# A change to a kernel

A Trainium2 kernel in raw Bass. Each change is traced through the code before it is run; then its result is given, and at the end why.

## The inputs

From the reference program:

~~~python
kernel_name = 'mk_adaln_ffn_d2_seqx_r4_9d24b6'
~~~

The reference program's inputs, by name, type and shape:

~~~text
x: float32 [128, 64, 1024]
itok_B_0_15: int32 [128]
itok_B_6_15: int32 [128]
L0_cond_weights: float32 [16, 64, 64]
L0_ffn_Wq: float32 [64, 1024]
L0_ffn_Wr: float32 [48, 64]
L0_ffn_aux_keys: float32 [256, 64]
L0_ffn_aux_values: float32 [256, 1024]
L0_ffn_Wvd: float32 [64, 1024]
L0_ffn_Wvu: float32 [1024, 64]
L0_ffn_Wu1: float32 [256, 1024]
L0_ffn_bu1: float32 [256]
L0_ffn_Wu2: float32 [1, 256]
L0_ffn_bu2: float32 [1]
L0_ffn_gate_w1: float32 []
L0_ffn_gate_bias: float32 []
L0_ffn_log_rel: float32 [256]
L1_cond_base_weight: float32 [1024, 1024]
L1_cond_base_bias: float32 [1024]
L1_cond_lora_A_w: float32 [32, 16, 1024]
L1_cond_lora_B_w: float32 [32, 1024, 16]
L1_ffn_W_base: float32 [1024, 1024]
L1_ffn_b_base: float32 [1024]
L1_ffn_enc0: float32 [32, 1024]
L1_ffn_enc1: float32 [8, 1024]
L1_ffn_coefs0: float32 [3, 1024, 32]
L1_ffn_coefs1: float32 [3, 1024, 8]
L1_ffn_mask0: bool [3, 1024, 32]
L1_ffn_mask1: bool [3, 1024, 8]
~~~

## The kernel

This version passes the check below. Parts that the changes do not touch are left out, as marked.

~~~python
from contextlib import ExitStack
import numpy as np
import concourse.bass as bass
from concourse import mybir
F32 = mybir.dt.float32
F32R = mybir.dt.float32r
I32 = mybir.dt.int32
U8 = mybir.dt.uint8
ALU = mybir.AluOpType
ACT = mybir.ActivationFunctionType
AX = mybir.AxisListType
P = 128
BATCH, CH, HID = 128, 64, 1024
NT = BATCH * CH // P
KC = HID // P
HALF = HID // 2
NCOND = 16
NLORA, RANK = 32, 16
NUNC = HID // 4
BOT = 64
RDIM = 48
NSLOT = 256
RENC = 40
# ... lines 24 to 28 left out
LBLK = NLORA * RANK // P
# ... lines 30 to 33 left out
VSLOTS = 5
PER = 5
TANH_C = 0.7978845608028654
def f(ap):
    return ap.bitcast(F32)
def product3(pe, out, a_hi, a_lo, b_hi, b_lo, start, stop, skip=False):
    pe.matmul(out, a_hi, b_hi, start=start, stop=False, skip_group_check=skip)
    pe.matmul(out, a_hi, b_lo, start=False, stop=False, skip_group_check=skip)
    return pe.matmul(out, a_lo, b_hi, start=False, stop=stop, skip_group_check=skip)
# ... lines 43 to 48 left out
def build(nc, t):
    with ExitStack() as top:
        def sem(name):
            return top.enter_context(nc.semaphore(name))
        def tile(stack, name, shape, dt=F32, side="left"):
            return stack.enter_context(nc.sbuf_tensor(name, shape, dt, side=side))
        t["w_kinds"] = nc.dram_tensor("w_kinds", (NCOND, CH, 4, CH), F32, kind="Internal").ap()
        t["wa_split"] = nc.dram_tensor("wa_split", (NLORA, P, 2, RANK), F32, kind="Internal").ap()
        t["bk_hi"] = nc.dram_tensor("bk_hi", (NLORA * RANK, HID), F32, kind="Internal").ap()
        t["bk_lo"] = nc.dram_tensor("bk_lo", (NLORA * RANK, HID), F32, kind="Internal").ap()
        pair = [top.enter_context(nc.psum_tensor(f"pair{n}", [P, HID], F32)) for n in range(4)]
# ... lines 60 to 74 left out
        with ExitStack() as folding:
# ... lines 76 to 81 left out
            v["x_loaded"] = [sem(f"v_x_loaded{r}") for r in range(VSLOTS)]
            v["w_loaded"] = [sem(f"v_w_loaded{r}") for r in range(VSLOTS)]
# ... lines 84 to 86 left out
            f_ = {"blk_raw": tile(folding, "blk_raw", [P, KC, P]), "bb": tile(folding, "bb", [P, KC])}
# ... lines 88 to 92 left out
            f_["m_hi"] = tile(top, "m_hi", [P, KC, HID], F32R, side="right")
            f_["m_lo"] = tile(top, "m_lo", [P, KC, HID], F32R, side="right")
# ... lines 95 to 123 left out
def var_load(sp, t, g, v, n, slot):
    x_off = sp.snap(n * (P * HID)) if not isinstance(n, int) else n * P * HID
    used = sp.snap(n - (VSLOTS - 1)) if not isinstance(n, int) else n - (VSLOTS - 1)
    ids = [sp.value_load(g["cond_ids"][:, bass.ds(n * 2 + b, 1)], min_val=0, max_val=NCOND - 1)
           for b in range(2)]
    offs = [sp.snap(i * (CH * 4 * CH)) for i in ids]
    if known_positive(used):
        sp.wait_ge(v["v_lo_ready"], used)
    sp.dma_start(v["v_x"][:, slot, :], bass.AP(t["x"].tensor, x_off, [[HID, P], [1, HID]])
                 ).then_inc(v["x_loaded"][slot], 16)
    if known_positive(used):
        sp.wait_ge(v["v_mm_done"], used)
    for b in range(2):
        src = bass.AP(t["w_kinds"].tensor, offs[b], [[4 * CH, CH], [CH, 2], [1, CH]])
        sp.dma_start(f(v["v_w"][b * CH:(b + 1) * CH, slot, :, b * CH:(b + 1) * CH]), src
                     ).then_inc(v["w_loaded"][slot], 16)
def var_hi(act, v, n, slot, s, turn):
    act.wait_ge(v["x_loaded"][slot], turn * 16)
    if known_positive(n - 1):
        act.wait_ge(v["v_mm_done"], n - 1)
    act.copy(v["v_hi"][:, s, :], v["v_x"][:, slot, :]).then_inc(v["v_hi_ready"], 1)
def var_lo(pool, v, n, slot, s):
    ready = n + 1 if isinstance(n, int) else pool.snap(n + 1)
    pool.wait_ge(v["v_hi_ready"], ready)
    pool.tensor_tensor(v["v_lo"][:, s, :], v["v_x"][:, slot, :], f(v["v_hi"][:, s, :]),
                       ALU.subtract).then_inc(v["v_lo_ready"], 1)
def var_mm(pe, v, n, slot, s, turn):
    pe.wait_ge(v["v_lo_ready"], n + 1)
    pe.wait_ge(v["w_loaded"][slot], turn * 32)
    if known_positive(n - 1):
        pe.wait_ge(v["v_bn_done"], n - 1)
    w_hi, w_lo = v["v_w"][:, slot, 0, :], v["v_w"][:, slot, 1, :]
    out = v["psum"][s]
    for h in range(2):
        c = slice(h * HALF, (h + 1) * HALF)
        last = product3(pe, out[:, c], w_hi, w_lo, v["v_hi"][:, s, c], v["v_lo"][:, s, c], True, True)
    last.then_inc(v["v_mm_done"], 1)
def var_stats(dve, spacer, g, v, n, s):
    dve.wait_ge(v["v_mm_done"], n + 1)
    if known_positive(n - 1):
        dve.wait_ge(v["v_aggr_done"], n - 1)
    dve.bn_stats(g["v_stats"][:, s, 0:6], v["psum"][s][:, 0:HALF])
    dve.bn_stats(g["v_stats"][:, s, 6:12], v["psum"][s][:, HALF:HID]).then_inc(v["v_bn_done"], 1)
    if known_positive(n - 1):
        dve.wait_ge(v["v_var_ready"], n - 1)
    wait_apart(dve, spacer, v["v_bn_done"], n + 1)
    dve.bn_aggr(g["v_mv"][:, s, :], g["v_stats"][:, s, :]).then_inc(v["v_aggr_done"], 1)
    dve.wait_ge(v["v_aggr_done"], n + 1)
    dve.tensor_copy(g["var"][:, bass.ds(n, 1)], g["v_mv"][:, s, 1:2]).then_inc(v["v_var_ready"], 1)
LEFT, RIGHT = slice(0, HALF), slice(HALF, HID)
def setup_stage(nc, t, g, v, f_, pair, sem, tile, folding):
    with ExitStack() as passing:
        fourier = tile(passing, "fourier", [P, KC, HID])
        kf = tile(passing, "kf", [P, KC, HID])
    k_hi = f_["k_hi"] = tile(folding, "k_hi", [P, KC, HID], F32R)
    k_lo = f_["k_lo"] = tile(folding, "k_lo", [P, KC, HID], F32R)
# ... lines 180 to 182 left out
    f_["blk_hi"] = tile(folding, "blk_hi", [P, 2, KC, P], F32R)
# ... lines 184 to 186 left out
    f_["blk_lo"] = tile(folding, "blk_lo", [P, 2, KC, P], F32R)
    with ExitStack() as early:
        enc = tile(early, "enc", [RENC, HID], F32, "right")
        enc_lo = tile(early, "enc_lo", [RENC, HID], F32R, "right")
        enc_hi = tile(early, "enc_hi", [RENC, HID], F32R, "right")
        cs_hi = tile(early, "cs_hi", [RENC, HID], F32R, "right")
        cs_lo = tile(early, "cs_lo", [RENC, HID], F32R, "right")
        w_kinds = tile(early, "w_kinds_sb", [CH, NCOND, 4, CH], F32R, "right")
    names = ("w_in enc_in coefs_in w_plus_ready w_hi_ready w_kinds_ready enc_hi_ready enc_cs_split "
             "wsum_ready cs_mm_done cs_hi_ready s_chain wvu_in wvu_hi_ready").split()
# ... lines 197 to 204 stand in the diff
                         ).then_inc(done[k], 16)
# ... lines 206 to 211 stand in the diff
        load_two(fourier, "fourier", 1, fourier_in)
        load_rows(0)
        load_two(fourier, "fourier", 2, fourier_in)
        load_rows(1)
        load_two(fourier, "fourier", 3, fourier_in)
# ... lines 217 to 243 stand in the diff
        act.dma_start(g["cond_ids"][:], t["cond_ids"]).then_inc(g["ids_in"], 16)
        act.dma_start(enc[:], t["enc"]).then_inc(s["enc_in"], 16)
        act.wait_ge(s["w_in"], 16)
        act.copy(w_kinds[:, :, 0, :], w_raw[:]).then_inc(s["w_hi_ready"], 1)
        act.wait_ge(s["w_plus_ready"], 1)
# ... lines 249 to 273 stand in the diff
            pool.tensor_tensor(k_lo[:, k, RIGHT], kf[:, k, RIGHT], f(k_hi[:, k, RIGHT]), ALU.subtract
                               ).then_inc(f_["k_right"], 1)
# ... lines 276 to 287 stand in the diff
            pe.wait_ge(fourier_in[k // 2], 16)
            for c in (LEFT, RIGHT):
                last = pe.matmul(cs_ps[0:RENC, c], coefs[:, 0, k * RENC:(k + 1) * RENC],
                                 fourier[:, k, c], start=(k == 0), stop=(k == KC - 1))
# ... lines 292 to 316 stand in the diff
        def link(ins):
            chain[0] += 1
            ins.then_inc(s["s_chain"], 1)
            dve.wait_ge(s["s_chain"], chain[0])
# ... lines 321 to 330 left out
        dve.tensor_tensor(w_plus[:], w_raw[:], id_b, ALU.add).then_inc(s["w_plus_ready"], 1)
        dve.wait_ge(s["w_hi_ready"], 2)
        dve.tensor_tensor(w_kinds[:, :, 3, :], w_plus[:], f(w_kinds[:, :, 2, :]), ALU.subtract
                          ).then_inc(s["w_kinds_ready"], 1)
        dve.wait_ge(s["enc_hi_ready"], 1)
# ... lines 336 to 368 stand in the diff
def fold_stage(nc, t, g, v, f_, pair, sem, tile):
    blk_raw, blk_hi, blk_lo = f_["blk_raw"], f_["blk_hi"], f_["blk_lo"]
    k_hi, k_lo, m_hi, m_lo = f_["k_hi"], f_["k_lo"], f_["m_hi"], f_["m_lo"]
    bk_hi, bk_lo = m_hi[:, KC - 1, :], m_lo[:, KC - 1, :]
    s = f_
    zpair = pair[2:4]
    NB = LBLK + KC
# ... lines 376 to 379 left out
    def sync(sp):
        def load_block(b):
            split, off = sp.snap(b), sp.snap(b * (P * HID))
            sp.wait_ge(s["blo_ready"], split)
# ... lines 384 to 393 stand in the diff
                if q == 2:
                    load_block(b + 2)
        for q in range(PER):
            row_load(NB - 1, q)
    def scalar(act):
        def block_hi(b, i):
            act.wait_ge(s["raw_loaded"], b * 16 + 16)
            act.copy(blk_hi[:, i], blk_raw[:]).then_inc(s["bhi_ready"], 1)
        def row_hi(b, q, i):
            var_hi(act, v, tile_of(b, q), q, (i + q) % 2, turn_of(b, q))
        def one(b, i, evac, last=False, old_rows=False):
            row_hi(b, 1, i)
            if old_rows:
                store(b - 1)
            row_hi(b, 2, i)
            if not last:
                block_hi(b + 1, 1 - i)
            row_hi(b, 3, i)
            row_hi(b, 4, i)
            if not last:
                row_hi(b + 1, 0, 1 - i)
            act.wait_ge(s["blk_done"], b + 1)
            evac(zpair[i])
        def evac_m(b):
            def go(z):
                act.copy(m_hi[:, bass.ds(b - LBLK, 1), :].rearrange("p a n -> p (a n)"), z[:]
                         ).then_inc(s["evac_hi_ready"], 1)
# ... lines 421 to 437 stand in the diff
            one(b, 0, evac_m(b))
            one(b + 1, 1, evac_m(b + 1))
        one(NB - 2, 0, evac_m(NB - 2))
        act.wait_ge(s["bk_stored"], 32 * LBLK)
        one(NB - 1, 1, evac_m(NB - 1), last=True)
    def gpsimd(pool):
        def row_lo(b, q, i):
            var_lo(pool, v, tile_of(b, q), q, (i + q) % 2)
        def split(b, i):
            ready = b + 1 if isinstance(b, int) else pool.snap(b + 1)
            pool.wait_ge(s["bhi_ready"], ready)
            pool.tensor_tensor(blk_lo[:, i], blk_raw[:], f(blk_hi[:, i]), ALU.subtract
                               ).then_inc(s["blo_ready"], 1)
        def one(b, i, last=False):
            row_lo(b, 1, i)
            row_lo(b, 2, i)
            if not last:
                split(b + 1, 1 - i)
            row_lo(b, 3, i)
# ... lines 457 to 464 stand in the diff
        one(NB - 2, 0)
        one(NB - 1, 1, last=True)
    def tensor(pe):
        units = [(k, h) for k in range(KC) for h in range(2)]
        cuts = (0, 3, 6, 9, 12, 16)
        def one(b, i, identity=False):
            pe.wait_ge(s["blo_ready"], b + 1)
            pe.wait_ge(s["banks_free"], b + 1)
            z = zpair[i]
# ... lines 474 to 482 stand in the diff
                if q == PER - 1:
                    if identity:
                        d = z[:, bass.ds((b - LBLK) * P, P)]
                        last = pe.matmul(d, g["ident_r"][:], g["ident_r"][:], start=False, stop=True,
# ... lines 487 to 493 stand in the diff
            one(b, 0, identity=True)
            one(b + 1, 1, identity=True)
    def vector(dve):
        spacer = g["spacer"][:]
# ... lines 498 to 526 stand in the diff
    b = {}
    with ExitStack() as passing:
        la_raw = tile(passing, "la_raw", [P, 2, 2, NLORA * RANK])
    for name, shape, dt in (
# ... lines 531 to 552 left out
    def wu_raw():
        return b["out_sb"][:].rearrange("p a (g c) -> p (a g) c", c=KC * GRP)
    def wq_raw(half):
        return b[("probs", "logits")[half]][:].rearrange("p (g c) -> p g c", c=KC * GRP)
    def lora_groups(p, part):
        return b["narrow"][:, A_GROUP[p]:A_GROUP[p] + 2, part].rearrange("p g k r -> p g (k r)")
    def wu_groups(part):
        return b["narrow"][:, 2:2 + NUG, part].rearrange("p g k r -> p g (k r)")
    def wq_groups(half, part):
        first = 2 + NUG + half * (NQG // 2)
        return b["narrow"][:, first:first + NQG // 2, part].rearrange("p g k r -> p g (k r)")
# ... lines 564 to 571 left out
    pm_ps = pair[1]
    pa_ps = pair[2][:, 0:HALF]
    mix_ps = pair[2][:, HALF:HID]
    score_ps = pair[3][:, 0:HALF]
    misc_ps = pair[3][:, HALF:HID]
    av_t = b["out_sb"][:].rearrange("p a (k n) -> p (a k) n", n=NSLOT)
    keys, wr, wtw = b["dot"], b["th"][0:RDIM, 0:2 * BOT], b["penalty"][0:BOT, 0:2 * BOT]
# ... lines 579 to 581 left out
    wa_split = b["pm_lo"][:].rearrange("p (l s r) -> p l s r", s=2, r=RANK)
# ... lines 583 to 587 left out
    moved = [sem(f"out_slot_moved{p}") for p in range(2)]
# ... lines 589 to 603 left out
    def sync(sp):
        def load_x(i, p):
            off = sp.snap(i * (P * HID)) if not isinstance(i, int) else i * P * HID
            split = sp.snap(i - 1) if not isinstance(i, int) else i - 1
            lora = [sp.value_load(g["lora_ids"][:, bass.ds(i * 2 + n, 1)], min_val=0,
                                  max_val=NLORA - 1) for n in range(2)]
# ... lines 610 to 621 left out
        def load_conditions(i, p):
            used = sp.snap(i - 1) if not isinstance(i, int) else i - 1
            cond = [sp.value_load(g["cond_ids"][:, bass.ds(i * 2 + n, 1)], min_val=0,
                                  max_val=NCOND - 1) for n in range(2)]
# ... lines 626 to 631 left out
                             bass.AP(t["w_kinds"].tensor, w_off[n], [[4 * CH, CH], [CH, 4], [1, CH]])
                             ).then_inc(loaded["bd"][p], 16)
        def load_adapters(i, p):
            lora = [sp.value_load(g["lora_ids"][:, bass.ds(i * 2 + n, 1)], min_val=0,
                                  max_val=NLORA - 1) for n in range(2)]
# ... lines 637 to 639 left out
            for n in range(2):
                sp.dma_start(f(b["wa"][:, p, :, n, :]),
                             bass.AP(t["wa_split"].tensor, wa_off[n], [[2 * RANK, P], [RANK, 2], [1, RANK]])
                             ).then_inc(done, 16)
                bk_h = bass.AP(t["bk_hi"].tensor, bk_off[n], [[HID, RANK], [1, HID]])
                bk_l = bass.AP(t["bk_lo"].tensor, bk_off[n], [[HID, RANK], [1, HID]])
                for base, dst, src in ((BOT, "rhs_b", bk_h), (BOT + 2 * RANK, "rhs_b", bk_h),
                                       (0, "rhs_c", bk_l)):
                    r0 = base + n * RANK
                    sp.dma_start(f(b[dst][r0:r0 + RANK, p, :]), src).then_inc(done, 16)
# ... lines 650 to 652 left out
        def store(j, p):
            off = sp.snap(j * (P * HID)) if not isinstance(j, int) else j * P * HID
            ready = sp.snap(j + 1) if not isinstance(j, int) else j + 1
            sp.wait_ge(s["out_ready"], ready)
            sp.dma_start(bass.AP(t["out"].tensor, off, [[HID, P], [1, HID]]), b["out_sb"][:, p, :]
                         ).then_inc(moved[p], 16)
        sp.wait_ge(v["v_mm_done"], NT)
        sp.wait_ge(g["base_in"], 64)
        load_lora_a(0)
        load_lora_a(1)
        load_x(0, 0)
        for p in range(2):
            sp.dma_start(b["out_sb"][:, p, :], t["wu1_t"][:, p, :]).then_inc(moved[p], 16)
        sp.dma_start(wr, t["wr"]).then_inc(s["router_in"], 16)
        sp.dma_start(keys[:], t["keys_t"]).then_inc(s["router_in"], 16)
        sp.dma_start(logrel, t["log_rel"]).then_inc(s["router_in"], 16)
        sp.dma_start(b["probs"][:], t["wq_t"][:, 0:NSLOT]).then_inc(s["wq_in"], 16)
        sp.dma_start(b["logits"][:], t["wq_t"][:, NSLOT:]).then_inc(s["wq_in"], 16)
# ... lines 671 to 675 left out
        sp.wait_ge(s["cleared"], 1)
# ... lines 677 to 684 left out
        for row, src in ((BOT, logrel_hi), (BOT + 1, logrel_lo)):
# ... lines 686 to 690 left out
        sp.wait_ge(s["wa_ready"], 1)
# ... lines 692 to 695 left out
        sp.wait_ge(s["const_cleared"], 1)
        sp.wait_ge(f_["bk_stored"], 32 * LBLK)
# ... lines 698 to 714 left out
        for p in range(2):
            sp.wait_ge(moved[p], 16 * (NT // 2 + 1))
# ... lines 717 to 730 left out
    def scalar(act):
        def split_x(i, p):
# ... lines 733 to 736 left out
            act.copy(b["xt_hi"][:, p, :], b["xt"][:, p, :]).then_inc(s["xhi_ready"], 1)
        def a_high(i):
            act.wait_ge(a_in[i % 2], 16 * (i // 2 + 1))
            if i > 1:
# ... lines 741 to 765 stand in the diff
        act.wait_ge(s["logrel_placed"], 64)
        def step(n, p):
            if has_old(n):
                act.wait_ge(s["s1b_done"], n)
                act.copy(b["pm_hi"][:, 0:HALF], pm_ps[:, 0:HALF]).then_inc(s["pm_hi0_ready"], 1)
                act.copy(b["pm_hi"][:, HALF:], pm_ps[:, HALF:]).then_inc(s["pm_hi1_ready"], 1)
                act.wait_ge(s["ut_done"], n)
                act.copy(b["lhs_a"][:], misc_ps[:, 0:P])
                act.copy(b["lhs_b"][0:BOT, :], misc_ps[0:BOT, 0:P]).then_inc(s["ut_ready"], 1)
            if has_new(n):
                act.wait_ge(s["s1a_done"], n + 1)
                act.copy(b["pa_hi"][:, p, :], pa_ps[:, 0:PAW]).then_inc(s["pa_hi_ready"], 1)
            if not isinstance(n, int) or n + 1 < NT:
                split_x(n + 1, 1 - p)
            if has_old(n):
                act.wait_ge(s["out_done"], n)
                act.wait_ge(moved[1 - p], arrived(n - 1, 1 - p, 16))
                act.copy(b["out_sb"][:, 1 - p, :], out_ps[:]).then_inc(s["out_ready"], 1)
            if has_new(n):
                act.wait_ge(s["qt_done"], n + 1)
                act.copy(b["q_a"][:], misc_ps[:, 0:P])
                act.copy(b["q_b"][0:BOT, :], misc_ps[0:BOT, 0:P]).then_inc(s["qt_ready"], 1)
# ... lines 788 to 802 left out
                act.activation(c1(UNC), c1(LTANH), ACT.Identity, scale=1.25,
                               bias=g["norm_var"][:, bass.ds(n, 1)]).then_inc(s["unc_ready"], 1)
# ... lines 805 to 807 left out
                act.wait_ge(s["et_done"], n + 1)
                act.copy(b["e_t"][:].rearrange("p c n -> p (c n)"), misc_ps[:, P:3 * P]
                         ).then_inc(s["et_ready"], 1)
        steps(act, step)
# ... lines 812 to 817 stand in the diff
            pool.tensor_tensor(lora_groups(p, 1), b["a_raw"][:, p], f(lora_groups(p, 0)), ALU.subtract)
            pool.tensor_tensor(b["xt_lo"][:, p, :], b["xt"][:, p, :], f(b["xt_hi"][:, p, :]),
                               ALU.subtract).then_inc(s["xlo_ready"], 1)
# ... lines 821 to 825 left out
    def tensor(pe):
        def v_chunks(ks):
            for k in ks:
                pe.wait_ge(f_["banks_free"], LBLK + k + 3)
                if k == 0:
                    pe.wait_ge(v["v_bn_done"], NT - 1)
                    pe.wait_ge(g["wvu_split"], 1)
                for h in range(2):
                    c = slice(h * HALF, (h + 1) * HALF)
                    last = product3(pe, out_ps[:, c], g["wvu_hi"][:, k, :], g["wvu_lo"][:, k, :],
                                    m_hi[:, k, c], m_lo[:, k, c], k == 0, k == KC - 1)
            if ks[-1] == KC - 1:
                last.then_inc(s["v_mm_ready"], 1)
        def wa_chunks(i):
            pe.wait_ge(s["a_split"], i + 1)
            if i == 0:
                pe.wait_ge(f_["banks_free"], LBLK + KC + 2)
            for j in range(2):
                k = 2 * i + j
# ... lines 845 to 873 stand in the diff
            for c in range(2):
                for k in range(KC):
                    last = pe.matmul(out_ps[:, c * BOT:(c + 1) * BOT], av_t[:, k, c * P:(c + 1) * P],
# ... lines 877 to 879 left out
        pe.wait_ge(s["cleared"], 1)
        def step(n, p):
# ... lines 882 to 886 left out
            for k in range(KC):
# ... lines 888 to 903 left out
                if k == 4:
                    pe.wait_ge(s["u_split"], n)
                    pe.transpose(misc_ps[:, 0:P], f(b["u_sb"][:]), g["ident"][:]).then_inc(s["ut_done"], 1)
# ... lines 907 to 931 left out
            if has_new(n):
# ... lines 933 to 941 left out
                if not has_old(n):
                    pe.wait_ge(s["const_placed"], 1)
# ... lines 944 to 981 left out
    def vector(dve):
        spacer = g["spacer"][:]
        chain = [0]
        def link(ins):
            chain[0] += 1
            ins.then_inc(s["m_chain"], 1)
            dve.wait_ge(s["m_chain"], chain[0])
        def a_low(i):
            dve.wait_ge(s["a_hi_ready"], i + 1)
# ... lines 991 to 996 stand in the diff
        dve.wait_ge(s["lvu_ready"], 1)
        link(dve.tensor_scalar(b["lv_d"][:], b["lv_u"][:], -1.0, None, ALU.add))
        link(dve.tensor_scalar(b["lv_is1"][:], b["lv_d"][:], 0.0, None, ALU.is_equal))
# ... lines 1000 to 1002 left out
        link(dve.tensor_tensor(b["lv_num"][:], b["lv_ln"][:], b["lv_is1"][:], ALU.add))
        link(dve.tensor_tensor(b["lv_num"][:], b["lv_num"][:], b["lv_d"][:], ALU.mult))
        link(dve.tensor_tensor(b["lv_log"][:], b["lv_num"][:], var, ALU.mult))
# ... lines 1006 to 1025 stand in the diff
        dve.wait_ge(s["router_mm_done"], 2)
        dve.tensor_scalar(router[0][:], score_ps[:, 2 * BOT:2 * BOT + NSLOT], float(RDIM) ** -0.5, None, ALU.mult)
        link(dve.tensor_scalar(router[1][:], keys[:], float(BOT) ** -0.5, None, ALU.mult))
        halves = [slice(h * NSLOT, (h + 1) * NSLOT) for h in range(2)]
        dve.tensor_copy(b["router_a"][:, halves[0]], router[0][:])
        link(dve.tensor_copy(b["router_a"][:, halves[1]], router[1][:]))
        for h in range(2):
# ... lines 1033 to 1048 stand in the diff
        dve.wait_ge(s["va_ready"], 1)
        for p in range(2):
            last = dve.tensor_tensor(b["rhs_b"][0:BOT, p, :], out_ps[0:BOT, :],
                                     f(b["rhs_a"][0:BOT, :]), ALU.subtract)
        last.then_inc(s["vb_ready"], 1)
        dve.wait_ge(s["mean_done"], 1)
        link(dve.tensor_scalar(b["mean"][:, 1:2], mix_ps[:, 0:1], 1.0 / (NT * P), 1e-6, ALU.mult, ALU.add))
        link(dve.reciprocal(b["mean"][:, 2:3], b["mean"][:, 1:2]))
# ... lines 1057 to 1062 stand in the diff
                dve.tensor_tensor(b["pm_lo"][:, 0:HALF], pm_ps[:, 0:HALF], f(b["pm_hi"][:, 0:HALF]),
                                  ALU.subtract)
                u_ps = misc_ps[:, 3 * P:3 * P + BOT]
                dve.wait_ge(s["u_done"], n)
# ... lines 1067 to 1070 left out
                dve.scalar_tensor_tensor(b["u_sb"][:, BOT:], u_ps, c1(SCALE), f(b["u_sb"][:, 0:BOT]),
                                         ALU.mult, ALU.subtract).then_inc(s["u_split"], 1)
                dve.wait_ge(s["pm_hi1_ready"], n)
                dve.tensor_tensor(b["pm_lo"][:, HALF:], pm_ps[:, HALF:], f(b["pm_hi"][:, HALF:]),
                                  ALU.subtract).then_inc(s["pm_lo1_ready"], 1)
# ... lines 1076 to 1079 left out
                dve.tensor_copy(b["lhs_c"][0:2 * RANK, :], b["hm"][:]).then_inc(s["hhi_ready"], 1)
                dve.tensor_copy(b["lhs_b"][BOT:BOT + 2 * RANK, :], b["hm"][:])
                dve.wait_ge(s["hhi_ready"], n)
                dve.tensor_tensor(b["lhs_b"][BOT + 2 * RANK:, :], b["hm"][:], f(b["lhs_c"][0:2 * RANK, :]),
                                  ALU.subtract).then_inc(s["h_ready"], 1)
            if has_new(n):
                dve.wait_ge(s["pa_hi_ready"], n + 1)
                dve.tensor_tensor(b["pa_lo"][:, p, :], pa_ps[:, 0:PAW], f(b["pa_hi"][:, p, :]),
                                  ALU.subtract).then_inc(s["pa_lo_ready"], 1)
                q_ps = mix_ps[:, NUNC:NUNC + BOT]
                dve.wait_ge(s["mixq_done"], n + 1)
                dve.tensor_copy(b["query"][:, 0:BOT], q_ps).then_inc(s["q_hi_ready"], 1)
# ... lines 1092 to 1099 left out
                wait_apart(dve, spacer, s["score_done"], n + 1)
                dve.max(b["top8"][:], score_ps[:, 0:NSLOT]).then_inc(s["top8_ready"], 1)
                wait_apart(dve, spacer, s["top8_ready"], n + 1)
# ... lines 1103 to 1107 left out
                wait_apart(dve, spacer, s["penalty_ready"], n + 1)
# ... lines 1109 to 1133 left out
                dve.tensor_scalar(c1(GATE), c1(GTANH), 0.5, 0.5, ALU.mult, ALU.add).then_inc(s["gate_ready"], 1)
# ... lines 1135 to 1139 left out
                dve.tensor_tensor(c1(SCALE), c1(GATED), c1(RSUM), ALU.mult).then_inc(s["scale_ready"], 1)
# ... lines 1141 to 1146 left out
    return {"sp": sync, "act": scalar, "pool": gpsimd, "pe": tensor, "dve": vector}
# ... lines 1148 to 1218 left out
~~~

## The check

Each version is built for the chip and then run in the instruction-level simulator with its race detector on. The run must end, and the outputs must be finite and agree with the reference within bounds. A version can fail by a data race, a semaphore race, a deadlock, NaN or inf, wrong values, a read of memory that it has not written, or a refusal by the build. The simulator fills memory that was never written with NaN and refuses most reads of bytes that still belong to an earlier tile. The race detector takes semaphore waits and drains, with what follows from them, as order. Queue order serves between TensorE's matmuls and transposes, except in the row-tile case below; on another engine it does not order a compute instruction's write after an earlier compute instruction's read, whatever the distance. It also counts as data races, when nothing orders them, two engines on one PSUM bank and 32-partition quadrant, reads included; two matmuls from different row tiles of one tiling mode into one bank and quadrant; and two Pool instructions in which different Q7 cores both read or both write the same 16 partitions, the cores being counted from each operand's start partition. A wait on an engine's compute instruction covers its earlier compute instructions. Most reads of SBUF or PSUM bytes last written under another tensor's name are refused, padding included.

## Change 1, to the kernel above

~~~diff
--- before.py
+++ after.py
@@ -197,8 +197,11 @@
     s = {n: sem(n) for n in names}
     fourier_in = [sem(f"fourier_in{k}") for k in range(KC // 2)]
     wbase_in = [sem(f"wbase_in{k}") for k in range(KC // 2)]
-    cs_ps = pair[2]
-    k_ps = (pair[3], pair[2])
+    cs_ps, k_ps, z0 = pair[2], pair[3], pair[2]
+    def slot_of(n):
+        return (n + 1) % VSLOTS
+    def turn(n):
+        return n // VSLOTS + 1
     def sync(sp):
         def load_two(dst, src, k, done):
             sp.dma_start(dst[:, 2 * k:2 * k + 2, :], t[src][2 * k:2 * k + 2].rearrange("k p n -> p k n")
@@ -206,6 +209,13 @@
         def load_rows(n):
             sp.dma_start(v["v_x"][:, n + 1, :], bass.AP(t["x"].tensor, n * P * HID, [[HID, P], [1, HID]])
                          ).then_inc(v["x_loaded"][n + 1], 16)
+        def load_picked_w(n):
+            ids = [sp.value_load(g["cond_ids"][:, 2 * n + b:2 * n + b + 1], min_val=0,
+                                 max_val=NCOND - 1) for b in range(2)]
+            for b in range(2):
+                src = f(w_kinds[:, bass.ds(ids[b], 1), 0:2, :]).rearrange("c n k d -> c (n k) d")
+                sp.dma_start(f(v["v_w"][b * CH:(b + 1) * CH, slot_of(n), :, b * CH:(b + 1) * CH]), src
+                             ).then_inc(v["w_loaded"][slot_of(n)], 16)
         sp.dma_start(coefs[:], t["coefs"]).then_inc(s["coefs_in"], 16)
         sp.dma_start(masks[:], t["masks"]).then_inc(s["coefs_in"], 16)
         load_two(fourier, "fourier", 0, fourier_in)
@@ -217,27 +227,36 @@
         sp.wait_ge(g["zeroed"], 1)
         sp.wait_ge(g["ids_in"], 16)
         sp.wait_ge(s["w_kinds_ready"], 1)
-        for n in range(2):
-            ids = [sp.value_load(g["cond_ids"][:, 2 * n + b:2 * n + b + 1], min_val=0,
-                                 max_val=NCOND - 1) for b in range(2)]
-            for b in range(2):
-                src = f(w_kinds[:, bass.ds(ids[b], 1), 0:2, :]).rearrange("c n k d -> c (n k) d")
-                sp.dma_start(f(v["v_w"][b * CH:(b + 1) * CH, n + 1, :, b * CH:(b + 1) * CH]), src
-                             ).then_inc(v["w_loaded"][n + 1], 16)
+        load_picked_w(0)
+        load_picked_w(1)
         load_two(kf, "w_base_t", 0, wbase_in)
+        load_rows(2)
+        sp.dma_start(f_["blk_raw"][:], left_block(t, 0)).then_inc(f_["raw_loaded"], 16)
+        load_picked_w(2)
+        load_two(kf, "w_base_t", 1, wbase_in)
         sp.wait_ge(s["w_kinds_ready"], 2)
         sp.dma_start(t["w_kinds"].rearrange("n c k d -> c n k d"), f(w_kinds[:])
                      ).then_inc(g["w_stored"], 16)
-        load_two(kf, "w_base_t", 1, wbase_in)
+        load_rows(3)
+        load_picked_w(3)
+        load_two(kf, "w_base_t", 2, wbase_in)
+        sp.dma_start(v["v_x"][:, 0, :], bass.AP(t["x"].tensor, 4 * P * HID, [[HID, P], [1, HID]])
+                     ).then_inc(v["x_loaded"][0], 16)
+        load_picked_w(4)
+        load_two(kf, "w_base_t", 3, wbase_in)
+        sp.wait_ge(f_["blo_ready"], 1)
+        sp.dma_start(f_["blk_raw"][:], left_block(t, P * HID)).then_inc(f_["raw_loaded"], 16)
         sp.wait_ge(g["w_stored"], 16)
-        var_load(sp, t, g, v, 2, 3)
-        load_two(kf, "w_base_t", 2, wbase_in)
-        sp.dma_start(f_["blk_raw"][:], left_block(t, 0)).then_inc(f_["raw_loaded"], 16)
-        load_two(kf, "w_base_t", 3, wbase_in)
-        var_load(sp, t, g, v, 3, 4)
+        for n in range(5, 9):
+            var_load(sp, t, g, v, n, slot_of(n))
     def scalar(act):
+        def rows_high(n):
+            var_hi(act, v, n, slot_of(n), n % 2, turn(n))
+        def block_high(b):
+            act.wait_ge(f_["raw_loaded"], 16 * b + 16)
+            act.copy(f_["blk_hi"][:, b], f_["blk_raw"][:]).then_inc(f_["bhi_ready"], 1)
         def k_high(k):
-            act.wait_ge(f_["k_sum_ready"], k + 1)
+            act.wait_ge(f_["k_sum_ready"], 2 * k + 2)
             act.copy(k_hi[:, k, :], kf[:, k, :]).then_inc(f_["k_hi_ready"], 1)
         act.dma_start(w_raw[:], t["cond_w"]).then_inc(s["w_in"], 16)
         act.dma_start(g["ident"][:], t["ident"]).then_inc(g["ident_in"], 16)
@@ -249,25 +268,30 @@
         act.copy(w_kinds[:, :, 2, :], w_plus[:]).then_inc(s["w_hi_ready"], 1)
         act.wait_ge(s["enc_in"], 16)
         act.copy(enc_hi[:], enc[:]).then_inc(s["enc_hi_ready"], 1)
-        var_hi(act, v, 0, 1, 0, 1)
-        var_hi(act, v, 1, 2, 1, 1)
+        rows_high(0)
+        rows_high(1)
         act.wait_ge(g["zeroed"], 1)
         act.dma_start(g["const_part"][0:1, :], t["b_base"]).then_inc(g["base_in"], 16)
         act.dma_start(f_["bb"][:], t["cond_bias"]).then_inc(g["base_in"], 16)
         act.dma_start(g["lora_ids"][:], t["lora_ids"]).then_inc(g["base_in"], 16)
         act.dma_start(g["lora_mask"][:], t["lora_mask"]).then_inc(g["base_in"], 16)
         act.dma_start(g["wvu_raw"][:], t["wvu"]).then_inc(s["wvu_in"], 16)
-        var_hi(act, v, 2, 3, 0, 1)
         act.wait_ge(s["cs_mm_done"], 1)
         act.mul(cs_hi[:], cs_ps[0:RENC, :], 0.5).then_inc(s["cs_hi_ready"], 1)
-        for k in range(KC):
+        rows_high(2)
+        k_high(0)
+        block_high(0)
+        rows_high(3)
+        for k in range(1, KC):
             k_high(k)
-            if k == 5:
-                act.wait_ge(f_["raw_loaded"], 16)
-                act.copy(f_["blk_hi"][:, 0], f_["blk_raw"][:]).then_inc(f_["bhi_ready"], 1)
-                var_hi(act, v, 3, 4, 1, 1)
+            if k >= 3:
+                rows_high(k + 1)
+        block_high(1)
         act.wait_ge(s["wvu_in"], 16)
         act.copy(g["wvu_hi"][:], g["wvu_raw"][:]).then_inc(s["wvu_hi_ready"], 1)
+        rows_high(9)
+        act.wait_ge(f_["blk_done"], 1)
+        act.copy(f_["m_hi"][:, KC - 1, :], z0[:]).then_inc(f_["evac_hi_ready"], 1)
     def gpsimd(pool):
         def k_low(k):
             pool.wait_ge(f_["k_hi_ready"], k + 1)
@@ -276,12 +300,20 @@
         pool.memset(f(v["v_w"][:]), 0.0)
         pool.memset(g["const_part"][:], 0.0).then_inc(g["zeroed"], 1)
         pool.memset(g["ones"][:], 1.0)
+        def rows_low(n):
+            var_lo(pool, v, n, slot_of(n), n % 2)
         for n in range(3):
-            var_lo(pool, v, n, n + 1, n % 2)
-        for k in range(KC):
+            rows_low(n)
+        k_low(0)
+        rows_low(3)
+        for k in range(1, KC):
             k_low(k)
-            if k == 5:
-                var_lo(pool, v, 3, 4, 1)
+            if k >= 3:
+                rows_low(k + 1)
+        pool.wait_ge(f_["bhi_ready"], 2)
+        pool.tensor_tensor(f_["blk_lo"][:, 1], f_["blk_raw"][:], f(f_["blk_hi"][:, 1]), ALU.subtract
+                           ).then_inc(f_["blo_ready"], 1)
+        rows_low(9)
     def tensor(pe):
         def cs_part(k):
             pe.wait_ge(s["wsum_ready"], 1)
@@ -292,25 +324,46 @@
             if k == KC - 1:
                 last.then_inc(s["cs_mm_done"], 1)
         def k_chunk(k):
+            e = slice(k * P, (k + 1) * P)
+            for h, c in enumerate((LEFT, RIGHT)):
+                if k == 0:
+                    pe.wait_ge(s["enc_cs_split"], 2)
+                else:
+                    pe.wait_ge(f_["k_sum_ready"], 2 * k - 1 + h)
+                product3(pe, k_ps[:, c], enc_hi[:, e], enc_lo[:, e], cs_hi[:, c], cs_lo[:, c], True, True
+                         ).then_inc(f_["k_mm_done"], 1)
+        def first_block(k):
             if k == 0:
-                pe.wait_ge(s["enc_cs_split"], 2)
-            if k > 1:
-                pe.wait_ge(f_["k_sum_ready"], k - 1)
-            e = slice(k * P, (k + 1) * P)
+                pe.wait_ge(f_["blo_ready"], 1)
+            pe.wait_ge(f_["k_left"], k + 1)
+            pe.wait_ge(f_["k_right"], k + 1)
             for c in (LEFT, RIGHT):
-                last = product3(pe, k_ps[k % 2][:, c], enc_hi[:, e], enc_lo[:, e], cs_hi[:, c], cs_lo[:, c],
-                                True, True)
-            last.then_inc(f_["k_mm_done"], 1)
+                last = product3(pe, z0[:, c], f_["blk_hi"][:, 0, k, :], f_["blk_lo"][:, 0, k, :],
+                                k_hi[:, k, c], k_lo[:, k, c], k == 0, k == KC - 1)
+            if k == KC - 1:
+                last.then_inc(f_["blk_done"], 1)
+        def rows_mm(n):
+            var_mm(pe, v, n, slot_of(n), n % 2, turn(n))
         for k in range(KC):
             cs_part(k)
             if k == 5:
-                var_mm(pe, v, 0, 1, 0, 1)
-        var_mm(pe, v, 1, 2, 1, 1)
-        for k in range(KC):
+                rows_mm(0)
+        rows_mm(1)
+        k_chunk(0)
+        k_chunk(1)
+        rows_mm(2)
+        k_chunk(2)
+        first_block(0)
+        rows_mm(3)
+        k_chunk(3)
+        first_block(1)
+        for k in range(4, KC):
             k_chunk(k)
-            if k == 1:
-                var_mm(pe, v, 2, 3, 0, 1)
-        var_mm(pe, v, 3, 4, 1, 1)
+            first_block(k - 2)
+            rows_mm(k)
+        first_block(KC - 2)
+        first_block(KC - 1)
+        rows_mm(8)
     def vector(dve):
         spacer = g["spacer"][:]
         chain = [0]
@@ -336,33 +389,47 @@
         dve.tensor_tensor(enc_lo[:], enc[:], f(enc_hi[:]), ALU.subtract).then_inc(s["enc_cs_split"], 1)
         def k_sum(k):
             dve.wait_ge(wbase_in[k // 2], 16)
-            dve.wait_ge(f_["k_mm_done"], k + 1)
-            dve.tensor_tensor(kf[:, k, :], kf[:, k, :], k_ps[k % 2][:, :], ALU.add).then_inc(f_["k_sum_ready"], 1)
+            for h, c in enumerate((LEFT, RIGHT)):
+                dve.wait_ge(f_["k_mm_done"], 2 * k + h + 1)
+                dve.tensor_tensor(kf[:, k, c], kf[:, k, c], k_ps[:, c], ALU.add).then_inc(f_["k_sum_ready"], 1)
         def k_low(k):
             dve.wait_ge(f_["k_hi_ready"], k + 1)
             dve.tensor_tensor(k_lo[:, k, LEFT], kf[:, k, LEFT], f(k_hi[:, k, LEFT]), ALU.subtract
                               ).then_inc(f_["k_left"], 1)
-        var_stats(dve, spacer, g, v, 0, 0)
+        def rows_stats(n):
+            var_stats(dve, spacer, g, v, n, n % 2)
+        rows_stats(0)
         dve.wait_ge(s["cs_hi_ready"], 1)
         dve.scalar_tensor_tensor(cs_lo[:], cs_ps[0:RENC, :], 0.5, f(cs_hi[:]), ALU.mult,
                                  ALU.subtract).then_inc(s["enc_cs_split"], 1)
-        var_stats(dve, spacer, g, v, 1, 1)
-        for k in range(KC):
+        rows_stats(1)
+        k_sum(0)
+        k_sum(1)
+        k_low(0)
+        dve.wait_ge(f_["bhi_ready"], 1)
+        dve.tensor_tensor(f_["blk_lo"][:, 0], f_["blk_raw"][:], f(f_["blk_hi"][:, 0]), ALU.subtract
+                          ).then_inc(f_["blo_ready"], 1)
+        rows_stats(2)
+        k_sum(2)
+        k_low(1)
+        rows_stats(3)
+        k_sum(3)
+        k_low(2)
+        for k in range(4, KC):
             k_sum(k)
-            if k:
-                k_low(k - 1)
-            if k == 2:
-                var_stats(dve, spacer, g, v, 2, 0)
-            if k == 6:
-                dve.wait_ge(f_["bhi_ready"], 1)
-                dve.tensor_tensor(f_["blk_lo"][:, 0], f_["blk_raw"][:], f(f_["blk_hi"][:, 0]), ALU.subtract
-                                  ).then_inc(f_["blo_ready"], 1)
+            k_low(k - 1)
+            if k < KC - 1:
+                rows_stats(k)
         dve.tensor_copy(g["ident_r"][:], g["ident"][:]).then_inc(f_["banks_free"], 2)
         k_low(KC - 1)
-        var_stats(dve, spacer, g, v, 3, 1)
+        rows_stats(7)
         dve.wait_ge(s["wvu_hi_ready"], 1)
         dve.tensor_tensor(g["wvu_lo"][:], g["wvu_raw"][:], f(g["wvu_hi"][:]), ALU.subtract
                           ).then_inc(g["wvu_split"], 1)
+        rows_stats(8)
+        dve.wait_ge(f_["evac_hi_ready"], 1)
+        dve.tensor_tensor(f_["m_lo"][:, KC - 1, :], z0[:], f(f_["m_hi"][:, KC - 1, :]), ALU.subtract
+                          ).then_inc(f_["banks_free"], 1)
     return {"sp": sync, "act": scalar, "pool": gpsimd, "pe": tensor, "dve": vector}
 def left_block(t, off):
     return bass.AP(t["left_blocks"].tensor, off, [[HID, P], [P, KC], [1, P]])
@@ -384,10 +451,6 @@
             sp.dma_start(blk_raw[:], left_block(t, off)).then_inc(s["raw_loaded"], 16)
         def row_load(b, q):
             var_load(sp, t, g, v, tile_of(b, q), q)
-        for q in range(PER):
-            row_load(0, q)
-        sp.wait_ge(s["blo_ready"], 1)
-        sp.dma_start(blk_raw[:], left_block(t, P * HID)).then_inc(s["raw_loaded"], 16)
         with sp.Fori(0, NB - 2) as b:
             for q in range(PER):
                 row_load(b + 1, q)
@@ -421,17 +484,15 @@
             return go
         def evac_bk(b):
             def go(z):
-                if b:
-                    act.wait_ge(s["bk_stored"], b * 32)
+                act.wait_ge(s["bk_stored"], b * 32)
                 act.copy(bk_hi, z[:]).then_inc(s["evac_hi_ready"], 1)
             return go
         def store(b):
             act.wait_ge(s["banks_free"], b + 3)
             for part, src in (("bk_hi", bk_hi), ("bk_lo", bk_lo)):
                 act.dma_start(t[part][b * P:(b + 1) * P, :], f(src)).then_inc(s["bk_stored"], 16)
-        row_hi(0, 0, 0)
-        for b in range(LBLK):
-            one(b, b % 2, evac_bk(b), old_rows=b > 0)
+        for b in range(1, LBLK):
+            one(b, b % 2, evac_bk(b), old_rows=True)
         store(LBLK - 1)
         with act.Fori(0, KC // 2 - 1) as j:
             b = j * 2 + LBLK
@@ -457,8 +518,8 @@
             row_lo(b, 4, i)
             if not last:
                 row_lo(b + 1, 0, 1 - i)
-        row_lo(0, 0, 0)
-        with pool.Fori(0, NB // 2 - 1) as j:
+        one(1, 1)
+        with pool.Fori(1, NB // 2 - 1) as j:
             b = j * 2
             one(b, 0)
             one(b + 1, 1)
@@ -474,9 +535,6 @@
             for q in range(PER):
                 for k, h in units[cuts[q]:cuts[q + 1]]:
                     c = slice(h * HALF, (h + 1) * HALF)
-                    if isinstance(b, int) and b == 0 and h == 0:
-                        pe.wait_ge(s["k_left"], k + 1)
-                        pe.wait_ge(s["k_right"], k + 1)
                     last = product3(pe, z[:, c], blk_hi[:, i, k, :], blk_lo[:, i, k, :],
                                     k_hi[:, k, c], k_lo[:, k, c], k == 0,
                                     k == KC - 1 and not identity, skip=identity)
@@ -487,7 +545,7 @@
                                          skip_group_check=True)
                     last.then_inc(s["blk_done"], 1)
                 var_mm(pe, v, tile_of(b, q), q, (i + q) % 2, turn_of(b, q))
-        for b in range(LBLK):
+        for b in range(1, LBLK):
             one(b, b % 2)
         with pe.Fori(0, KC // 2) as j:
             b = j * 2 + LBLK
@@ -498,29 +556,30 @@
         def one(b, i, lo, hi, beside=None):
             for q in range(PER):
                 var_stats(dve, spacer, g, v, tile_of(b, q), (i + q) % 2)
-                if beside is not None and q < PER - 1:
+                if beside is not None:
                     beside(b, q)
             dve.wait_ge(s["evac_hi_ready"], b + 1)
             dve.tensor_tensor(lo, zpair[i][:], f(hi), ALU.subtract).then_inc(s["banks_free"], 1)
         def const_step(b, q):
-            n = b * (PER - 1) + q
-            k, src = n // 2, (k_hi, k_lo)[n % 2]
-            if n:
-                dve.wait_ge(s["c_chain"], n)
-            else:
-                dve.wait_ge(g["base_in"], 64)
-                dve.wait_ge(s["k_right"], KC)
-            dve.scalar_tensor_tensor(part[:], f(src[:, k, :]), s["bb"][:, k:k + 1], part[:], ALU.mult,
+            if q % 2 == 0:
+                return
+            k, lo = b - LBLK, q // 2
+            src = (k_hi, k_lo)[lo][:, bass.ds(k, 1), :].rearrange("p a n -> p (a n)")
+            dve.wait_ge(s["c_chain"], k * 2 + (lo + 1))
+            dve.scalar_tensor_tensor(part[:], f(src), s["bb"][:, bass.ds(k, 1)], part[:], ALU.mult,
                                      ALU.add).then_inc(s["c_chain"], 1)
         def m_rows(b):
             return [m[:, bass.ds(b - LBLK, 1), :].rearrange("p a n -> p (a n)") for m in (m_lo, m_hi)]
         part = g["const_part"]
-        for b in range(LBLK):
-            one(b, b % 2, bk_lo, bk_hi, const_step)
+        for b in range(1, LBLK):
+            one(b, b % 2, bk_lo, bk_hi)
+        dve.wait_ge(g["base_in"], 64)
+        dve.wait_ge(s["k_right"], KC)
+        dve.memset(spacer, 0.0).then_inc(s["c_chain"], 1)
         with dve.Fori(0, KC // 2) as j:
             b = j * 2 + LBLK
-            one(b, 0, *m_rows(b))
-            one(b + 1, 1, *m_rows(b + 1))
+            one(b, 0, *m_rows(b), const_step)
+            one(b + 1, 1, *m_rows(b + 1), const_step)
     return {"sp": sync, "act": scalar, "pool": gpsimd, "pe": tensor, "dve": vector}
 def main_stage(nc, t, g, v, f_, pair, sem, tile, st):
     m_hi, m_lo = f_["m_hi"], f_["m_lo"]
@@ -741,25 +800,25 @@
                 act.wait_ge(s["wa_mm_done"], i - 1)
             act.copy(a_part(i, 0), la_raw[:, i % 2]).then_inc(s["a_hi_ready"], 1)
         act.wait_ge(v["v_mm_done"], NT)
+        a_high(0)
+        a_high(1)
         act.wait_ge(s["lvu_ready"], 1)
         act.activation(b["lv_ln"][:], b["lv_u"][:], ACT.Ln).then_inc(s["ln_ready"], 1)
-        a_high(0)
-        a_high(1)
         split_x(0, 0)
-        for p in range(2):
-            act.wait_ge(moved[p], 16)
-        act.copy(wu_groups(0), wu_raw()).then_inc(s["wu_hi_ready"], 1)
-        act.wait_ge(s["wq_in"], 32)
-        act.copy(wq_groups(0, 0), wq_raw(0))
-        act.copy(wq_groups(1, 0), wq_raw(1)).then_inc(s["wu_hi_ready"], 1)
-        a_high(2)
-        a_high(3)
         act.wait_ge(s["const_done"], 1)
         act.wait_ge(s["const_cleared"], 1)
         for row in (2 * RANK, BOT):
             for p in range(2):
                 last = act.copy(b["rhs_c"][row:row + 1, p, :], pm_ps[row:row + 1, :])
         last.then_inc(s["const_hi_ready"], 1)
+        for p in range(2):
+            act.wait_ge(moved[p], 16)
+        act.copy(wu_groups(0), wu_raw()).then_inc(s["wu_hi_ready"], 1)
+        a_high(2)
+        act.wait_ge(s["wq_in"], 32)
+        act.copy(wq_groups(0, 0), wq_raw(0))
+        act.copy(wq_groups(1, 0), wq_raw(1)).then_inc(s["wu_hi_ready"], 1)
+        a_high(3)
         act.wait_ge(s["v_mm_ready"], 1)
         act.copy(b["rhs_a"][:], out_ps[:]).then_inc(s["va_ready"], 1)
         act.wait_ge(s["gates_ready"], 1)
@@ -812,6 +871,8 @@
     def gpsimd(pool):
         pool.wait_ge(v["v_mm_done"], NT)
         pool.memset(f(b["bd"][:]), 0.0).then_inc(s["cleared"], 1)
+        pool.wait_ge(s["cleared"], 1)
+        pool.memset(f(b["rhs_c"][2 * RANK:BOT, :, :]), 0.0).then_inc(s["const_cleared"], 1)
         def split_x(i, p):
             ready = i + 1 if isinstance(i, int) else pool.snap(i + 1)
             pool.wait_ge(s["xhi_ready"], ready)
@@ -845,29 +906,29 @@
                 last = product3(pe, misc_ps, g["wvu_hi"][:, k, :], g["wvu_lo"][:, k, :],
                                 a_part(i, 0)[:, j, :], a_part(i, 1)[:, j, :], k == 0, k == KC - 1)
             last.then_inc(s["wa_mm_done"], 1)
-        v_chunks((0, 1, 2))
-        wa_chunks(0)
-        v_chunks((3, 4))
-        wa_chunks(1)
-        v_chunks((5, 6))
-        pe.wait_ge(s["router_in"], 48)
-        pe.matmul(score_ps[0:BOT, 0:2 * BOT], wr[:, 0:BOT], wr, start=True, stop=True
-                  ).then_inc(s["router_mm_done"], 1)
-        wa_chunks(2)
-        v_chunks((7,))
-        pe.wait_ge(s["wtw_ready"], 1)
-        pe.matmul(score_ps[:, 2 * BOT:2 * BOT + NSLOT], wtw, keys[0:BOT, :], start=True, stop=True
-                  ).then_inc(s["router_mm_done"], 1)
-        wa_chunks(3)
+        v_chunks((0, 1))
         pe.wait_ge(v["v_bn_done"], NT)
-        pe.wait_ge(f_["c_chain"], 2 * KC)
+        pe.wait_ge(f_["c_chain"], 2 * KC + 1)
         for h in range(2):
             c = slice(h * HALF, (h + 1) * HALF)
             last = pe.matmul(pm_ps[:, c], g["ones"][:], g["const_part"][:, c], start=True, stop=True)
         last.then_inc(s["const_done"], 1)
+        v_chunks((2, 3, 4))
+        wa_chunks(0)
+        pe.wait_ge(s["router_in"], 48)
+        pe.matmul(score_ps[0:BOT, 0:2 * BOT], wr[:, 0:BOT], wr, start=True, stop=True
+                  ).then_inc(s["router_mm_done"], 1)
+        v_chunks((5,))
+        wa_chunks(1)
+        v_chunks((6, 7))
+        pe.wait_ge(s["wtw_ready"], 1)
+        pe.matmul(score_ps[:, 2 * BOT:2 * BOT + NSLOT], wtw, keys[0:BOT, :], start=True, stop=True
+                  ).then_inc(s["router_mm_done"], 1)
         pe.wait_ge(s["lsum1_ready"], 1)
         pe.matmul(mix_ps[:, 0:1], g["ones"][:], b["mean"][:, 0:1], start=True, stop=True
                   ).then_inc(s["mean_done"], 1)
+        wa_chunks(2)
+        wa_chunks(3)
         def value_operand():
             pe.wait_ge(s["av_in"], 32)
             pe.wait_ge(s["vb_ready"], 1)
@@ -991,6 +1052,8 @@
             dve.tensor_tensor(a_part(i, 1), la_raw[:, i % 2], f(a_part(i, 0)), ALU.subtract
                               ).then_inc(s["a_split"], 1)
         dve.wait_ge(v["v_mm_done"], NT)
+        a_low(0)
+        a_low(1)
         dve.wait_ge(v["v_var_ready"], NT)
         var = g["var"][:]
         dve.tensor_scalar(b["lv_u"][:], var, 1.0, None, ALU.add).then_inc(s["lvu_ready"], 1)
@@ -1006,20 +1069,22 @@
         dve.tensor_reduce(b["mean"][:, 0:1], b["lv_log"][:], AX.X, ALU.add).then_inc(s["lsum1_ready"], 1)
         dve.memset(f(b["q_b"][BOT:P, :]), 1.0)
         dve.memset(f(b["lhs_c"][:]), 1.0)
-        dve.memset(f(b["rhs_c"][2 * RANK:BOT, :, :]), 0.0).then_inc(s["const_cleared"], 1)
-        a_low(0)
-        a_low(1)
+        dve.wait_ge(s["router_mm_done"], 1)
+        dve.tensor_copy(wtw, score_ps[0:BOT, 0:2 * BOT]).then_inc(s["wtw_ready"], 1)
         dve.wait_ge(s["wu_hi_ready"], 1)
         dve.tensor_tensor(wu_groups(1), wu_raw(), f(wu_groups(0)), ALU.subtract
                           ).then_inc(s["wu_split"], 1)
-        dve.wait_ge(s["router_mm_done"], 1)
-        dve.tensor_copy(wtw, score_ps[0:BOT, 0:2 * BOT]).then_inc(s["wtw_ready"], 1)
         a_low(2)
         dve.wait_ge(s["wu_hi_ready"], 2)
         for half in range(2):
             last = dve.tensor_tensor(wq_groups(half, 1), wq_raw(half), f(wq_groups(half, 0)), ALU.subtract)
         last.then_inc(s["wu_split"], 1)
         a_low(3)
+        dve.wait_ge(s["const_hi_ready"], 1)
+        for p in range(2):
+            last = dve.tensor_tensor(b["rhs_c"][BOT:BOT + 1, p, :], pm_ps[BOT:BOT + 1, :],
+                                     f(b["rhs_c"][BOT:BOT + 1, p, :]), ALU.subtract)
+        last.then_inc(s["const_placed"], 1)
         dve.wait_ge(s["router_in"], 48)
         link(dve.tensor_copy(logrel_hi, logrel))
         dve.tensor_tensor(logrel_lo, logrel, f(logrel_hi), ALU.subtract).then_inc(s["router_split"], 1)
@@ -1033,16 +1098,6 @@
             last = dve.tensor_tensor(b["router_b"][0:BOT, halves[h]], router[h][0:BOT, :],
                                      f(b["router_a"][0:BOT, halves[h]]), ALU.subtract)
         last.then_inc(s["router_split"], 1)
-        dve.wait_ge(s["wa_mm_done"], KC // 2)
-        wa3 = misc_ps.rearrange("p (l r) -> p l r", r=RANK)
-        link(dve.tensor_copy(wa_split[:, :, 0, :], wa3))
-        dve.tensor_tensor(wa_split[:, :, 1, :], wa3, f(wa_split[:, :, 0, :]), ALU.subtract
-                          ).then_inc(s["wa_ready"], 1)
-        dve.wait_ge(s["const_hi_ready"], 1)
-        for p in range(2):
-            last = dve.tensor_tensor(b["rhs_c"][BOT:BOT + 1, p, :], pm_ps[BOT:BOT + 1, :],
-                                     f(b["rhs_c"][BOT:BOT + 1, p, :]), ALU.subtract)
-        last.then_inc(s["const_placed"], 1)
         dve.wait_ge(s["row_in"], 48)
         dve.tensor_scalar(b["gates"][:, 3:6], b["gates"][:, 0:3], 0.5, None, ALU.mult
                           ).then_inc(s["gates_ready"], 1)
@@ -1057,6 +1112,11 @@
         link(dve.tensor_scalar(b["lv_num"][:], b["lv_log"][:], b["mean"][:, 2:3], 0.5, ALU.mult, ALU.mult))
         dve.tensor_scalar(g["norm_var"][:], b["lv_num"][:], 1.25, None, ALU.add
                           ).then_inc(s["norm_ready"], 1)
+        dve.wait_ge(s["wa_mm_done"], KC // 2)
+        wa3 = misc_ps.rearrange("p (l r) -> p l r", r=RANK)
+        link(dve.tensor_copy(wa_split[:, :, 0, :], wa3))
+        dve.tensor_tensor(wa_split[:, :, 1, :], wa3, f(wa_split[:, :, 0, :]), ALU.subtract
+                          ).then_inc(s["wa_ready"], 1)
         def step(n, p):
             if has_old(n):
                 dve.wait_ge(s["pm_hi0_ready"], n)
~~~

### Trace

1. Hunks in order.
- Setup head: `k_ps` becomes pair[3] alone; `z0` is pair[2], shared with `cs_ps`; `slot_of` and `turn` are new.
- Setup sync: tiles 2 to 8 and blocks 0 and 1 are loaded here.
- Setup scalar, gpsimd, tensor, vector: k chunks go by halves, block 0 is multiplied into `z0`, rows 0 to 8 are done, row 9 is split, `m_hi/m_lo[:, KC-1]` are written.
- Fold: block 0 leaves every loop; `const_step` moves from blocks 0..3 to blocks 4..11, with `c_chain` one higher.
- Main: `rhs_c` memset moves to Pool; the const matmul, `a_high`, `a_low`, `wa_ready` and router parts are reordered.

2. Slots and turns. Tile 0 gives slot 1, turn 1; tile 4 slot 0, turn 1; tile 5 slot 1, turn 2; tile 9 slot 0, turn 2. Tiles 0..8 in setup plus 11 blocks of 5 make 64 = NT. Tile 9 has parity 1, which equals (i + q) % 2 for block 1. Tile 9's load comes from the first fold trip, `row_load(b + 1, q)` with b = 0, and setup's `rows_high(9)` waits for `x_loaded[0]` at 32. SP reaches that load without needing anything from it. The counts agree.

3. Half-wise k chunks. For k = 1 PE waits `k_sum_ready` at 1 and 2; DVE waits `k_mm_done` at 2k+h+1, so 3 and 4; ACT waits 2k+2 = 4. At k = 7 these are 13/14, 15/16 and 16. Left and right halves are separate 2 KiB banks, so DVE on one and PE on the other do not collide.

4. Can setup stall? DVE `k_sum(1)` needs only `k_chunk(1)`, ahead of `rows_mm(2)` on PE. `first_block(0)` needs `k_left` 1 and `blo_ready` 1, both before `rows_stats(2)` on DVE. At k = 4, PE `first_block(2)` needs `k_left` 3, from `k_low(2)` after `k_sum(3)`. At the end `first_block(7)` needs `k_left` 8 from `k_low(KC - 1)`, ahead of `rows_stats(7)`; `rows_mm(8)` needs `v_bn_done` 7, given at k = 6. ACT's `rows_high(9)` needs `v_mm_done` 8. SP's wait `blo_ready >= 1` stands after all four kf loads. No cycle appears.

5. Does `z0` overwrite a live `cs_ps`? `first_block(0)` waits `k_left`, a DVE increment after `cs_lo` was written, and `cs_lo` waited `cs_hi_ready`. Both readers are done. Start is at k == 0 in each bank, and no other start enters pair[2] before the last chunk.

6. Block 0 handover. `banks_free` gets 2 after the last `k_sum`, then 1 after `m_lo`; fold block 1 in pair[3] waits 2, block 2 in pair[2] waits 3. `evac_hi_ready` is 1, so block 1 waits 2. `store(0)` waits 3 and `evac_bk(1)` waits `bk_stored` 32. Pool starts with `one(1, 1)`, then pairs from 2 to 9, then 10 and 11. These fit. If the right-side `early` tiles lie under m_hi and m_lo, the DMA reads of `w_kinds` are still ordered: SP waits `w_stored`, then loads 5..8, whose `w_loaded` PE waits before `v_mm_done` 9, which DVE waits.

7. `const_step` arithmetic. The memset raises `c_chain` to 1. Block 4 q = 1 waits 1, q = 3 waits 2; block 11 has k = 7 and waits 15 and 16; the end is 17 = `2 * KC + 1`, which PE awaits. `k_lo` LEFT, DVE's own writes, is covered by `k_left`, PE's `blk_done`, ACT's `evac_hi_ready` and DVE's wait on it.

8. Lifetime of what `const_step` reads. `src` is `k_hi` or `k_lo`, and `s["bb"]` is the scalar; all three are allocated with `tile(folding, ...)`. The tiles DVE touches after the last matmul, such as `g["v_stats"]`, `g["v_mv"]` and `g["spacer"]`, are outside that stack. Main's gate on SP, ACT and Pool is only `wait_ge(v["v_mm_done"], NT)`. Question: does that gate cover the last `const_step`?
- Block 11 holds tiles 59..63. `const_step(11, 1)` follows the stats of tile 60, and `const_step(11, 3)` those of tile 62.
- PE's tile 63 waits `v_bn_done >= n - 1` = 62, raised by the stats of tile 61. The wait covers DVE's instructions up to there, so q = 1 is covered.
- q = 3 comes after tile 62's stats. No other wait of PE before tile 63's matmul reaches it: `banks_free` for block 11 is 12, given at the end of block 9.
So the read of `k_lo[:, 7, :]` and `bb[:, 7]` may still run once `v_mm_done` is 64. Formerly the last const read came in block 3, far behind the gate.

9. Who writes there? After the gate SP at once issues `load_lora_a(0)`, `load_x(0, 0)`, `out_sb`, `wr`, `keys`, `probs`, `logits`; ACT copies into `narrow`; Pool clears `bd` and, new, `rhs_c` rows 32..63. None waits `c_chain`, `v_bn_done` 63 or 64, or anything else from DVE in its printed lines. PE alone waits `c_chain`. If main's left-side tiles take folding's bytes, as the staged stacks suggest, a write over the 4 KiB of `k_lo[:, 7]` or over `bb` is unordered against DVE's read. The allocation list is left out, so the exact tile cannot be named.

10. Remaining main changes. `const_done` waits `v_bn_done` NT before pair[1] is overwritten. `a_high(2)` waits `wa_mm_done` 1, which PE gives after the const matmul and `v_chunks((2, 3, 4))`; no cycle. Pool's `rhs_c` memset precedes ACT's row copies by `const_cleared`. `wa_ready` now follows DVE's wait on `row_in` 48; whether SP issues those loads before its own `wa_ready` wait is in left-out lines.

11. Weighing. Counts, slots and the setup pipeline close. The uncovered access is `const_step(11, 3)` reading folding memory beyond the `v_mm_done` gate. Order, not timing, decides for the detector, so an overlapping main write would be reported as a data race. What remains doubtful is the overlap, since the layout is unseen. The forecast is a data race between DVE's last const read and an early main-stage write.

Verdict before the run: it fails with a data race (chance of passing: 36 in 100).

### Result

The version failed with a data race.

~~~text
RaceCondition: Single-core race (core 0)
WRITE(t_dot) without proper synchronization with prior op READ(k_lo) which is DVE instruction #354, but this WRITE is only synchronized with DVE instructions through #345. The current op is SDMA packets on HWDGE queue of SP (qSPDynamicHW) engines 0,1,2,3,4,5,6,7,8,9,10,11,12,13,14,15 (#223 on engine 0).
Prior Instruction I-4067 : DVE TensorScalarPtr out=[dt.float32@const_part_set:[[1024, 128], [1, 1024]]] in=[dt.float32@k_lo_set:R[DVE_tmp_4068][[8192, 128], [1, 1024]], dt.float32@bb_set:R[DVE_tmp_4030][[8, 128], [1, 1]], dt.float32@const_part_set:[[1024, 128], [1, 1024]]] op0=AluOpType.mult reverse0=False op1=AluOpType.add reverse1=False apply_transpose=False is_tensor_scalar_addr=False is_scalar_tensor_tensor=True is_tensor_tensor_scan=False negate_second_output=False  update:S[c_chain]++1
Current Instruction I-821 :  SP DMACopy out=[dt.float32@t_dot_set:[[256, 128], [1, 256]]] in=[dt.float32@in_keys_t_set:[[256, 128], [1, 256]]] queue=qSPDynamicHW mode=Copy oob_is_err=True cce_op=AluOpType.bypass single_packet=False ant_dge_precooked=True  update:S[m_router_in]+=16
~~~

## Trying a fix

Steps 8 and 9 found it: DVE #354 is `const_step(11, 3)` reading `k_lo`, SP's `keys` load writes `t_dot`, and #345 is tile 61's second `bn_stats`. Both const reads must precede that instruction; using q = 0 and 1 covers every engine behind `v_mm_done`.

~~~diff
--- before.py
+++ after.py
@@ -562,7 +562,7 @@
             dve.tensor_tensor(lo, zpair[i][:], f(hi), ALU.subtract).then_inc(s["banks_free"], 1)
         def const_step(b, q):
-            if q % 2 == 0:
+            if q > 1:
                 return
-            k, lo = b - LBLK, q // 2
+            k, lo = b - LBLK, q
             src = (k_hi, k_lo)[lo][:, bass.ds(k, 1), :].rearrange("p a n -> p (a n)")
             dve.wait_ge(s["c_chain"], k * 2 + (lo + 1))
~~~

Block 11's const reads now follow the stats of tiles 59 and 60. Tile 61's `v_bn_done` 62 covers both, and PE awaits it before `v_mm_done` 64, so SP, ACT, Pool and DVE's own later writes are ordered. Each block still waits 2k+1 and 2k+2, ending at 17. The main risk is a hidden second fault, such as `row_in` depending on `wa_ready` in left-out lines; it weighs moderately. Chance of passing: 84 in 100.

The patched version failed with a data race.

~~~text
RaceCondition: Serialization hazard (Pool instruction with Q7 core 0 writing SBUF partitions 32-47 then Pool instruction with Q7 core 2 writing SBUF partitions 32-47): the earlier instruction is Pool instruction #93 and engine Pool is only synchronized with Pool instructions through #92 when the current instruction issues; two Q7 cores both reading, or both writing, the same 16 SBUF partitions at the same time can corrupt data and hang the Pool engine (seen on trn2 hardware). Make the Pool engine wait for the earlier instruction's completion before it issues the current one.
Earlier instruction:
I-2124 :  PL Memset wait:S[m_cleared]>=1 out=[dt.float32@t_rhs_c_set+65536:[[2048, 32], [1, 2048]]] mode=Const constant=0  update:S[m_const_cleared]++1
Current instruction:
[cut]
~~~

### A second try, on top of the first

The first fault is gone: the `t_dot` message no longer appears, and another one that it hid now shows. Pool #93 is the memset of `rhs_c[2 * RANK:BOT]`, which change 1 moved from DVE to Pool. It starts at partition 32, so core 0 writes partitions 32-47. The current instruction is cut from the message; its core 2 writes partitions 32-47, which fits an operand that starts at partition 0. It is likely the `lora_groups` subtract of `split_x`, the next printed Pool computation. Pool waits `cleared` before the memset, hence order through #92, but never for #93: `xhi_ready` comes from ACT, whose `split_x(0, 0)` precedes its `const_cleared` wait. Pool must therefore await its own `const_cleared`. Placed directly after the memset, this wait covers whatever Pool issues next. The `bd` memset already has such a wait.

~~~diff
--- before.py
+++ after.py
@@ -874,4 +874,5 @@
         pool.wait_ge(s["cleared"], 1)
         pool.memset(f(b["rhs_c"][2 * RANK:BOT, :, :]), 0.0).then_inc(s["const_cleared"], 1)
+        pool.wait_ge(s["const_cleared"], 1)
         def split_x(i, p):
             ready = i + 1 if isinstance(i, int) else pool.snap(i + 1)
~~~

The wait targets the memset just issued, so it cannot stall, and the count of `const_cleared` stays 1 for SP and ACT. Every later Pool instruction is then ordered after #93. What remains open is a third fault further on: `row_in` against `wa_ready` in left-out lines, or a misplaced wait among the reordered main steps. Both earlier messages are now closed, so passing looks likely. Chance of passing: 85 in 100.

The patched version passed the check.

The pass confirms both cures; the patched version was not run on a chip. Nothing of the change is given up: `const_step` stays in blocks 4 to 11, and the Pool wait closes an overlap of two Pool instructions. The first hunk alone failed; the second alone was not run, but it leaves the uncovered read of `k_lo` in place. "Both const reads must precede that instruction" is too strict: a wait on `c_chain` 17 by each writer would also serve. Reading #345 assumed one instruction in `wait_apart`, whose lines are left out, and naming `lora_groups` was a guess.

## Why change 1 failed

The first rule is the check's: semaphore waits and drains order accesses, and a wait on an engine's compute instruction covers its earlier compute instructions, none of its later ones. The Trainium skill's architecture overview calls unsynchronized access to one memory a real hazard. Before the change the const steps ended in block 3, long before the gate. On a chip, a DMA landing early would corrupt `const_part`; whether it would land that early was not tried.

The second rule is that two Pool instructions need a wait that covers the earlier one, or an explicit drain, between them when different Q7 cores both read or both write the same 16 partitions, the cores being counted from the operand's start partition. The check states it, and the Trainium skill's GPSIMD page says that consecutive Pool instructions are no barrier between the cores. Before the change DVE did this memset, so no Q7 core took part in it.

The trace in hindsight. Step 8 decided it: "`const_step(11, 3)` those of tile 62", against PE's 62 from tile 61. Its words "is only `wait_ge(v["v_mm_done"], NT)`" are false for SP, which also waits `base_in` 64; that comes from ACT's DMAs, so the finding stands.

Step 9 guessed the overlap because the allocation list is left out; the message settles it as `t_dot` over `k_lo`. Its sentence that none of the listed writers waits for anything from DVE in its printed lines is false for ACT's printed copies into `narrow`: they stand after ACT's wait for `lvu_ready`, which DVE raises after its last const step. It holds for SP's `keys` load, which is the write in the message. Step 5 rested on the unprinted `v["psum"]`.

Step 10 checked the moved `rhs_c` memset against ACT alone and missed Pool's own following instructions, which the patched version separates by a wait. Its open question about `row_in` is settled by the pass: no deadlock there. The other counts hold on recounting: 64 tiles, `c_chain` 17, `banks_free` 12 before block 11.

To carry over. When a read of a stage's scratch tile moves later in a loop, find the last one and check that every engine or queue writing those bytes in the next stage waits, directly or through other engines, on an increment that is ordered at or after it. A gate on a count that another engine's compute instruction raises covers only that engine's own earlier compute instructions and what it awaited. When an instruction moves to Pool, compare its start partition with those of its Pool neighbours, and see that a wait that covers the earlier one, or an explicit drain, stands between two in which different cores would both read or both write the same 16 partitions.
